# Conditioned transformer block: modulated norms, rotary attention, gated feed-forward

A Trainium2 kernel in Tile, and a series of changes to it. Each change is traced through the code, then its result is given.

The kernel first turns the condition into per-channel gains and shifts with two small matmul layers. For each batch it then normalises blocks of 512 rows, transposes them on the tensor engine, and projects them to `qT`, `kT` and `v`, rotating the first two. Attention runs over 64 units of 128 query rows and four heads; the scores of the next unit are interleaved with the transposes and weighted sums of the current one, and `project` writes the residual tiles `x1` one query row-block late. The feed-forward pass normalises `x1`, applies a gated layer, adds the result in place and stores each block. Tile orders all instructions by the tiles they access, and a slot passes to the next tile of its tag only when every accessor of the old tile is finished.

## The inputs

The reference program's inputs, by name, type and shape:

~~~text
x: float32 [2, 2048, 512]
cond_1024: float32 [2, 512]
L0_cond_g1: float32 [512]
L0_cond_g2: float32 [512]
L0_cond_w_qkv: float32 [512, 1536]
L0_cond_b_qkv: float32 [1536]
L0_cond_w_ao: float32 [512, 512]
L0_cond_b_ao: float32 [512]
L0_cond_w_fc: float32 [512, 4096]
L0_cond_b_fc: float32 [4096]
L0_cond_w_fo: float32 [2048, 512]
L0_cond_b_fo: float32 [512]
L0_cond_w_t1: float32 [512, 1024]
L0_cond_b_t1: float32 [1024]
L0_cond_w_t2: float32 [512, 2048]
L0_cond_b_t2: float32 [2048]
~~~

## The kernel

This version passes the check below.

~~~python
import math
from contextlib import ExitStack
import numpy as np
import concourse.bass as bass
import concourse.tile as tile
from concourse import mybir
from concourse.masks import make_identity
from concourse._compat import with_exitstack
F32 = mybir.dt.float32
AF = mybir.ActivationFunctionType
ALU = mybir.AluOpType
AX = mybir.AxisListType
PSUM = bass.MemoryType.PSUM
P = 128
B, T, D, H = 2, 2048, 512, 16
HD = D // H
DFF = 4 * D
EPS = float(np.finfo(np.float32).eps)
KC = D // P
TB = 512
NB = T // TB
NT = TB // P
NKT = T // P
NG = D // P
NF = DFF // P
C_BQK = 0
C_G1 = C_BQK + 2 * KC
C_G2 = C_G1 + KC
C_BT1 = C_G2 + KC
C_BT2 = C_BT1 + 2 * KC
C_BFC = C_BT2 + 4 * KC
C_COND = C_BFC + 2 * NF
NCOL = C_COND + B * KC
@with_exitstack
def tile_cond_block(
    ctx: ExitStack,
    tc: tile.TileContext,
    x: bass.AP,
    cols: bass.AP,
    rows: bass.AP,
    w_qkv: bass.AP,
    w_ao: bass.AP,
    w_fc: bass.AP,
    w_fo: bass.AP,
    w_t1: bass.AP,
    w_t2: bass.AP,
    cos_t: bass.AP,
    sin_t: bass.AP,
    rot: bass.AP,
    out: bass.AP,
):
    nc = tc.nc
    mm = nc.tensor.matmul
    const = ctx.enter_context(tc.tile_pool(name="const", bufs=1))
    xq = ctx.enter_context(tc.tile_pool(name="xq", bufs=NB + 1))
    stat = ctx.enter_context(tc.tile_pool(name="stat", bufs=2))
    cv = const.tile([P, NCOL], F32, name="cv")
    nc.sync.dma_start(out=cv, in_=cols)
    ident = const.tile([P, P], F32, name="ident")
    make_identity(nc, ident)
    epsc = const.tile([P, 1], F32, name="epsc")
    nc.vector.memset(epsc, EPS)
    gain = const.tile([P, 2, B, KC], F32, name="gain")
    shift = const.tile([P, 2, B, KC], F32, name="shift")
    with tc.tile_pool(name="tw", bufs=1) as tw, tc.tile_pool(
        name="tps", bufs=1, space=PSUM
    ) as tps:
        wt1 = tw.tile([P, KC, 2 * D], F32, name="wt1")
        nc.sync.dma_start(out=wt1, in_=w_t1.rearrange("(k p) n -> p k n", p=P))
        wt2 = []
        for i in range(4):
            w = tw.tile([P, KC, D], F32, name=f"wt2_{i}")
            nc.sync.dma_start(
                out=w,
                in_=w_t2[:, i * D : (i + 1) * D].rearrange("(k p) n -> p k n", p=P),
            )
            wt2.append(w)
        cond = cv[:, C_COND : C_COND + B * KC].rearrange("p (k b) -> p k b", b=B)
        ps1 = tps.tile([P, 2 * KC, B], F32, name="ps1")
        for n in range(2 * KC):
            for k in range(KC):
                mm(
                    ps1[:, n, :],
                    wt1[:, k, n * P : (n + 1) * P],
                    cond[:, k, :],
                    start=(k == 0),
                    stop=(k == KC - 1),
                )
        t1 = tw.tile([P, 2 * KC, B], F32, name="t1")
        nc.vector.tensor_tensor(
            t1,
            ps1,
            cv[:, C_BT1 : C_BT1 + 2 * KC].unsqueeze(2).to_broadcast([P, 2 * KC, B]),
            ALU.add,
        )
        sg1 = tw.tile([P, KC, B], F32, name="sg1")
        nc.scalar.activation(sg1, t1[:, KC:, :], AF.Sigmoid)
        nc.vector.tensor_tensor(sg1, sg1, t1[:, KC:, :], ALU.mult)
        nc.vector.tensor_tensor(sg1, sg1, t1[:, :KC, :], ALU.mult)
        ps2 = tps.tile([P, 4 * KC, B], F32, name="ps2")
        for n in range(4 * KC):
            for k in range(KC):
                mm(
                    ps2[:, n, :],
                    wt2[n // KC][:, k, (n % KC) * P : (n % KC + 1) * P],
                    sg1[:, k, :],
                    start=(k == 0),
                    stop=(k == KC - 1),
                )
        t2 = tw.tile([P, 4 * KC, B], F32, name="t2")
        nc.vector.tensor_tensor(
            t2,
            ps2,
            cv[:, C_BT2 : C_BT2 + 4 * KC].unsqueeze(2).to_broadcast([P, 4 * KC, B]),
            ALU.add,
        )
        for n in range(2):
            g = cv[:, C_G1 + n * KC : C_G1 + (n + 1) * KC]
            for b in range(B):
                nc.vector.tensor_copy(
                    shift[:, n, b, :], t2[:, 2 * n * KC : (2 * n + 1) * KC, b]
                )
                nc.vector.scalar_tensor_tensor(
                    gain[:, n, b, :],
                    t2[:, (2 * n + 1) * KC : (2 * n + 2) * KC, b],
                    1.0,
                    g,
                    ALU.add,
                    ALU.mult,
                )
    wao = const.tile([P, KC, D], F32, name="wao")
    brow = const.tile([P, 3, D], F32, name="brow")
    rotm = const.tile([P, P], F32, name="rotm")
    def mean_square(dst, src, pool, name):
        junk = pool.tile([P, D], F32, tag="xn", name=name)
        nc.scalar.activation(junk, src, AF.Square, accum_out=dst)
    def rstd_of(dst, ss):
        nc.scalar.activation(dst, ss, AF.Sqrt, bias=epsc, scale=1.0 / D)
        nc.vector.reciprocal(dst, dst)
    def modulate(hT, xt, t, rstd, n, b, pool, pspool, name):
        xn = pool.tile([P, D], F32, tag="xn", name=f"xn_{name}")
        nc.vector.tensor_scalar(xn, xt[:, t, :], rstd, None, ALU.mult)
        pt = pspool.tile([P, KC, P], F32, tag="tr", name=f"pt_{name}")
        for c in range(KC):
            nc.tensor.transpose(pt[:, c, :], xn[:, c * P : (c + 1) * P], ident)
        for c in range(KC):
            dst = hT[c][:, t * P : (t + 1) * P]
            nc.vector.tensor_scalar(
                dst,
                pt[:, c, :],
                gain[:, n, b, c : c + 1],
                shift[:, n, b, c : c + 1],
                ALU.mult,
                ALU.add,
            )
    for b in range(B):
        x1 = []
        ss2 = stat.tile([P, NB * NT], F32, tag="ss2", name=f"ss2_{b}")
        with tc.tile_pool(name=f"qkv{b}", bufs=1) as qkvp:
            qT = [
                xq.tile([P, NG, TB], F32, tag="xq", name=f"qT_{b}_{j}") for j in range(NB)
            ]
            kT = [
                qkvp.tile([P, NG, TB], F32, name=f"kT_{b}_{j}") for j in range(NB)
            ]
            v = [qkvp.tile([P, NT, D], F32, name=f"v_{b}_{j}") for j in range(NB)]
            with tc.tile_pool(name=f"a1_{b}", bufs=1) as wp, tc.tile_pool(
                name=f"a2_{b}", bufs=2
            ) as ap, tc.tile_pool(name=f"a3_{b}", bufs=3) as ap3, tc.tile_pool(
                name=f"ah_{b}", bufs=6
            ) as hp, tc.tile_pool(name=f"aps_{b}", bufs=2, space=PSUM) as aps:
                wqkv = []
                for i in range(3):
                    w = wp.tile([P, KC, D], F32, name=f"wqkv_{b}_{i}")
                    nc.sync.dma_start(
                        out=w,
                        in_=w_qkv[:, i * D : (i + 1) * D].rearrange(
                            "(k p) n -> p k n", p=P
                        ),
                    )
                    wqkv.append(w)
                    if b == 0 and i == 0:
                        nc.sync.dma_start(out=rotm, in_=rot)
                        nc.sync.dma_start(out=brow, in_=rows.partition_broadcast(P))
                x_b, hTs, tabs, rstds = {}, {}, {}, {}
                def start_block(j):
                    xt = ap.tile([P, NT, D], F32, tag="x", name=f"x_{b}_{j}")
                    nc.sync.dma_start(
                        out=xt,
                        in_=x[b, j * TB : (j + 1) * TB, :].rearrange(
                            "(t p) d -> p t d", p=P
                        ),
                    )
                    x_b[j] = xt
                    ct = ap.tile([P, TB], F32, tag="cos", name=f"cos_{b}_{j}")
                    nc.sync.dma_start(out=ct, in_=cos_t[:, j * TB : (j + 1) * TB])
                    st = ap.tile([P, TB], F32, tag="sin", name=f"sin_{b}_{j}")
                    nc.sync.dma_start(out=st, in_=sin_t[:, j * TB : (j + 1) * TB])
                    tabs[j] = (ct, st)
                    ss = stat.tile([P, NT], F32, tag="ss", name=f"ss_{b}_{j}")
                    for t in range(NT):
                        mean_square(
                            ss[:, t : t + 1], x_b[j][:, t, :], ap3, f"sq_{b}_{j}_{t}"
                        )
                    rstds[j] = stat.tile([P, NT], F32, tag="rs", name=f"rs_{b}_{j}")
                    rstd_of(rstds[j], ss)
                    hTs[j] = [
                        hp.tile([P, TB], F32, tag="hT", name=f"hT_{b}_{j}_{c}")
                        for c in range(KC)
                    ]
                def norm_tile(j, t):
                    modulate(
                        hTs[j],
                        x_b[j],
                        t,
                        rstds[j][:, t : t + 1],
                        0,
                        b,
                        ap3,
                        aps,
                        f"a_{b}_{j}_{t}",
                    )
                def rotate(j, n, qs):
                    ct, st = tabs[j]
                    pr = aps.tile([P, TB], F32, tag="pr", name=f"pr_{b}_{j}_{n}")
                    mm(pr, rotm, qs, start=True, stop=True)
                    tt = ap.tile([P, TB], F32, tag="tt", name=f"tt_{b}_{j}_{n}")
                    nc.vector.tensor_tensor(tt, pr, st, ALU.mult)
                    nc.gpsimd.tensor_tensor(qs, qs, ct, ALU.mult)
                    dst = (qT if n < NG else kT)[j][:, n % NG, :]
                    nc.vector.tensor_tensor(dst, qs, tt, ALU.add)
                start_block(0)
                for t in range(NT):
                    norm_tile(0, t)
                for j in range(NB):
                    hT = hTs[j]
                    pend = None
                    for n in range(2 * NG):
                        pq = aps.tile([P, TB], F32, tag="pq", name=f"pq_{b}_{j}_{n}")
                        for k in range(KC):
                            mm(
                                pq,
                                wqkv[n // NG][:, k, (n % NG) * P : (n % NG + 1) * P],
                                hT[k],
                                start=(k == 0),
                                stop=(k == KC - 1),
                            )
                        qs = ap3.tile([P, TB], F32, tag="qs", name=f"qs_{b}_{j}_{n}")
                        nc.scalar.activation(
                            qs, pq, AF.Identity, bias=cv[:, C_BQK + n : C_BQK + n + 1]
                        )
                        if pend is not None:
                            rotate(j, *pend)
                        pend = (n, qs)
                    for t in range(NT):
                        pv = aps.tile([P, D], F32, tag="pv", name=f"pv_{b}_{j}_{t}")
                        for k in range(KC):
                            mm(
                                pv,
                                hT[k][:, t * P : (t + 1) * P],
                                wqkv[2][:, k, :],
                                start=(k == 0),
                                stop=(k == KC - 1),
                            )
                        nc.vector.tensor_tensor(v[j][:, t, :], pv, brow[:, 0, :], ALU.add)
                        if t == 0:
                            rotate(j, *pend)
                            if j + 1 < NB:
                                start_block(j + 1)
                    if j + 1 < NB:
                        for t in range(NT):
                            norm_tile(j + 1, t)
            with tc.tile_pool(name=f"bs_{b}", bufs=8) as bs, tc.tile_pool(
                name=f"b4_{b}", bufs=4
            ) as bp4, tc.tile_pool(name=f"b2_{b}", bufs=2) as bp, tc.tile_pool(
                name=f"bps4_{b}", bufs=4, space=PSUM
            ) as ps4, tc.tile_pool(
                name=f"bps2_{b}", bufs=2, space=PSUM
            ) as ps2, tc.tile_pool(
                name=f"bps1_{b}", bufs=1, space=PSUM
            ) as ps1:
                if b == 0:
                    nc.sync.dma_start(
                        out=wao, in_=w_ao.rearrange("(k p) n -> p k n", p=P)
                    )
                scale = 1.0 / math.sqrt(HD)
                class Unit:
                    def __init__(self, qt, g):
                        self.qt, self.g, self.nm = qt, g, f"{b}_{qt}_{g}"
                        self.s = [
                            bs.tile([P, T], F32, tag="s", name=f"s_{self.nm}_{j}")
                            for j in range(4)
                        ]
                        self.pm = bp.tile([P, 4, NB], F32, tag="pm", name=f"pm_{self.nm}")
                    def scores(self, kb):
                        q, qs = qT[self.qt // NT], (self.qt % NT) * P
                        pps = []
                        for j in range(4):
                            r = slice(32 * j, 32 * j + 32)
                            pp = ps4.tile(
                                [P, TB], F32, tag="sc", name=f"sc_{self.nm}_{kb}_{j}"
                            )
                            mm(
                                pp,
                                q[r, self.g, qs : qs + P],
                                kT[kb][r, self.g, :],
                                start=True,
                                stop=True,
                            )
                            pps.append(pp)
                        for j, pp in enumerate(pps):
                            nc.vector.tensor_scalar(
                                self.s[j][:, kb * TB : (kb + 1) * TB],
                                pp,
                                scale,
                                None,
                                ALU.mult,
                                ALU.max,
                                accum_out=self.pm[:, j, kb : kb + 1],
                            )
                    def softmax(self):
                        nm = self.nm
                        negm = bp.tile([P, 4], F32, tag="negm", name=f"negm_{nm}")
                        nc.vector.tensor_reduce(negm, self.pm, AX.X, ALU.max, negate=True)
                        rs = bp.tile([P, 4], F32, tag="rs", name=f"rs_{nm}")
                        for j in range(4):
                            nc.scalar.activation(
                                self.s[j],
                                self.s[j],
                                AF.Exp,
                                bias=negm[:, j : j + 1],
                                accum_out=rs[:, j : j + 1],
                            )
                        nc.vector.reciprocal(rs, rs)
                        self.rb = bp.tile([P, 4, HD], F32, tag="rb", name=f"rb_{nm}")
                        nc.gpsimd.tensor_copy(
                            self.rb, rs.unsqueeze(2).to_broadcast([P, 4, HD])
                        )
                    def turn(self, kt):
                        tp = ps2.tile([P, 4, P], F32, tag="tp", name=f"tp_{self.nm}_{kt}")
                        for j in range(4):
                            nc.tensor.transpose(
                                tp[:, j, :], self.s[j][:, kt * P : (kt + 1) * P], ident
                            )
                        pt = bp4.tile([P, 4, P], F32, tag="pt", name=f"pt_{self.nm}_{kt}")
                        if kt < NKT // 2:
                            nc.scalar.copy(pt, tp)
                        else:
                            nc.vector.tensor_copy(pt, tp)
                        return pt
                    def weigh(self, kt, pt):
                        if kt == 0:
                            self.po = ps1.tile([P, P], F32, tag="po", name=f"po_{self.nm}")
                        for j in range(4):
                            h0 = (4 * self.g + j) * HD
                            mm(
                                self.po[32 * j : 32 * j + 32, :],
                                v[kt // NT][:, kt % NT, h0 : h0 + HD],
                                pt[:, j, :],
                                start=(kt == 0),
                                stop=(kt == NKT - 1),
                            )
                    def spread(self):
                        pr = ps1.tile([P, P], F32, tag="pm", name=f"pr_{self.nm}")
                        mm(
                            pr,
                            self.rb.rearrange("p j d -> p (j d)"),
                            ident,
                            start=True,
                            stop=True,
                        )
                        self.rt = bp.tile([P, P], F32, tag="rt", name=f"rt_{self.nm}")
                        nc.scalar.copy(self.rt, pr)
                    def finish(self):
                        nc.vector.tensor_tensor(
                            attnTs[self.qt][:, self.g, :], self.po, self.rt, ALU.mult
                        )
                def project(qt):
                    j, t = divmod(qt, NT)
                    py = ps1.tile([P, D], F32, tag="pm", name=f"py_{b}_{qt}")
                    for c in range(KC):
                        mm(
                            py,
                            attnTs[qt][:, c, :],
                            wao[:, c, :],
                            start=(c == 0),
                            stop=(c == KC - 1),
                        )
                    if t == 0:
                        x1.append(xq.tile([P, NT, D], F32, tag="xq", name=f"x1_{b}_{j}"))
                    xt = x1[j][:, t, :]
                    nc.vector.tensor_tensor(xt, py, xrs[qt], ALU.add)
                    nc.scalar.activation(
                        xrs[qt], xt, AF.Square, accum_out=ss2[:, qt : qt + 1]
                    )
                attnTs, xrs = {}, {}
                units = [(qt, g) for qt in range(NKT) for g in range(NG)]
                cur = Unit(*units[0])
                for kb in range(NB):
                    cur.scores(kb)
                cur.softmax()
                prev = None
                for i, (qt, g) in enumerate(units):
                    if g == 0:
                        attnTs[qt] = bp.tile(
                            [P, NG, P], F32, tag="attnT", name=f"attnT_{b}_{qt}"
                        )
                        xr = bp.tile([P, D], F32, tag="xr", name=f"xr_{b}_{qt}")
                        nc.sync.dma_start(out=xr, in_=x[b, qt * P : (qt + 1) * P, :])
                        nc.gpsimd.tensor_tensor(xr, xr, brow[:, 1, :], ALU.add)
                        xrs[qt] = xr
                    nxt = Unit(*units[i + 1]) if i + 1 < len(units) else None
                    pend = None
                    for kt in range(NKT):
                        pt = cur.turn(kt)
                        if nxt is not None and kt % 2 == 0 and kt < 2 * NB:
                            nxt.scores(kt // 2)
                        if pend is not None:
                            cur.weigh(*pend)
                        pend = (kt, pt)
                        if kt == 1:
                            cur.spread()
                        if kt == 4 and g == 0 and qt > 0:
                            project(qt - 1)
                        if nxt is not None and kt == 2 * NB - 1:
                            nxt.softmax()
                    cur.weigh(*pend)
                    cur.finish()
                    cur = nxt
                project(NKT - 1)
        with tc.tile_pool(name=f"c1_{b}", bufs=1) as wp, tc.tile_pool(
            name=f"c2_{b}", bufs=2
        ) as cp, tc.tile_pool(
            name=f"ch_{b}", bufs=6
        ) as hp, tc.tile_pool(name=f"cu_{b}", bufs=NF + 1) as up, tc.tile_pool(
            name=f"cps_{b}", bufs=2, space=PSUM
        ) as cps:
            wfc, wfo = {}, []
            for i in range(4):
                for i2 in (i, 4 + i):
                    w = wp.tile([P, KC, D], F32, name=f"wfc_{b}_{i2}")
                    nc.sync.dma_start(
                        out=w,
                        in_=w_fc[:, i2 * D : (i2 + 1) * D].rearrange(
                            "(k p) n -> p k n", p=P
                        ),
                    )
                    wfc[i2] = w
            for i in range(4):
                w = wp.tile([P, KC, D], F32, name=f"wfo_{b}_{i}")
                nc.sync.dma_start(
                    out=w,
                    in_=w_fo[i * D : (i + 1) * D, :].rearrange("(k p) n -> p k n", p=P),
                )
                wfo.append(w)
            rstd2 = stat.tile([P, NB * NT], F32, tag="rs2", name=f"rs2_{b}")
            rstd_of(rstd2, ss2)
            hTs = {}
            def norm_tile2(j, t):
                if t == 0:
                    hTs[j] = [
                        hp.tile([P, TB], F32, tag="hT", name=f"gT_{b}_{j}_{c}")
                        for c in range(KC)
                    ]
                i = j * NT + t
                modulate(
                    hTs[j], x1[j], t, rstd2[:, i : i + 1], 1, b, cp, cps, f"c_{b}_{i}"
                )
                nc.gpsimd.tensor_tensor(
                    x1[j][:, t, :], x1[j][:, t, :], brow[:, 2, :], ALU.add
                )
            for t in range(NT):
                norm_tile2(0, t)
            for j in range(NB):
                hT = hTs[j]
                us = []
                for f in range(NF):
                    pa = cps.tile([P, TB], F32, tag="pa", name=f"pa_{b}_{j}_{f}")
                    pg = cps.tile([P, TB], F32, tag="pg", name=f"pg_{b}_{j}_{f}")
                    for pd, w in ((pg, wfc[4 + f // 4]), (pa, wfc[f // 4])):
                        for k in range(KC):
                            mm(
                                pd,
                                w[:, k, (f % 4) * P : (f % 4 + 1) * P],
                                hT[k],
                                start=(k == 0),
                                stop=(k == KC - 1),
                            )
                    ba = cv[:, C_BFC + f : C_BFC + f + 1]
                    bg = cv[:, C_BFC + NF + f : C_BFC + NF + f + 1]
                    sg = cp.tile([P, TB], F32, tag="sg", name=f"sg_{b}_{j}_{f}")
                    nc.scalar.activation(sg, pg, AF.Sigmoid, bias=bg)
                    nc.vector.scalar_tensor_tensor(sg, pg, bg, sg, ALU.add, ALU.mult)
                    u = up.tile([P, TB], F32, tag="u", name=f"u_{b}_{j}_{f}")
                    nc.vector.scalar_tensor_tensor(u, pa, ba, sg, ALU.add, ALU.mult)
                    us.append(u)
                for t in range(NT):
                    po = cps.tile([P, D], F32, tag="tr", name=f"pf_{b}_{j}_{t}")
                    for f in range(NF):
                        mm(
                            po,
                            us[f][:, t * P : (t + 1) * P],
                            wfo[f // 4][:, f % 4, :],
                            start=(f == 0),
                            stop=(f == NF - 1),
                        )
                    nc.vector.tensor_tensor(
                        x1[j][:, t, :], po, x1[j][:, t, :], ALU.add
                    )
                    if j + 1 < NB:
                        norm_tile2(j + 1, t)
                nc.sync.dma_start(
                    out=out[b, j * TB : (j + 1) * TB, :].rearrange(
                        "(t p) d -> p t d", p=P
                    ),
                    in_=x1[j],
                )
def _rope_tables():
    f32 = np.float32
    inv = f32(1.0) / np.power(f32(10000.0), np.arange(0, HD, 2, dtype=f32) / f32(HD))
    ang = np.arange(T, dtype=f32)[:, None] * inv[None, :].astype(f32)
    chan = (np.arange(P) % HD) // 2
    rot = np.zeros((P, P), f32)
    i = np.arange(0, P, 2)
    rot[i + 1, i] = -1.0
    rot[i, i + 1] = 1.0
    cos, sin = (np.ascontiguousarray(f(ang).astype(f32).T[chan]) for f in (np.cos, np.sin))
    return cos, sin, rot
def kernel(**inputs):
    import concourse.bacc as _bacc
    from concourse.bass_utils import run_bass_kernel_spmd as _run
    w = {k.removeprefix("L0_cond_"): np.ascontiguousarray(v) for k, v in inputs.items()}
    def chunks(v):
        return v.reshape(-1, P).T
    cond = w["cond_1024"].T.reshape(KC, P, B).transpose(1, 0, 2).reshape(P, KC * B)
    cols = np.concatenate(
        [
            chunks(w["b_qkv"][: 2 * D]),
            chunks(w["g1"]),
            chunks(w["g2"]),
            chunks(w["b_t1"]),
            chunks(w["b_t2"]),
            chunks(w["b_fc"]),
            cond,
        ],
        axis=1,
    )
    rows = np.stack([w["b_qkv"][2 * D :], w["b_ao"], w["b_fo"]])
    cos, sin, rot = _rope_tables()
    given = {
        "x": w["x"],
        "cols": cols,
        "rows": rows,
        "w_qkv": w["w_qkv"],
        "w_ao": w["w_ao"],
        "w_fc": w["w_fc"],
        "w_fo": w["w_fo"],
        "w_t1": w["w_t1"],
        "w_t2": w["w_t2"],
        "cos": cos,
        "sin": sin,
        "rot": rot,
    }
    nc = _bacc.Bacc("TRN2", target_bir_lowering=False, num_devices=1)
    arrays, args = {}, []
    for name, a in given.items():
        a = np.ascontiguousarray(a)
        arrays[f"in_{name}_dram"] = a
        args.append(
            nc.dram_tensor(
                f"in_{name}_dram", a.shape, mybir.dt.from_np(a.dtype), kind="ExternalInput"
            ).ap()
        )
    args.append(nc.dram_tensor("out_0_dram", (B, T, D), F32, kind="ExternalOutput").ap())
    with tile.TileContext(nc) as tc:
        tile_cond_block(tc, *args)
    r = _run(nc, [arrays], core_ids=[0])
    return r.results[0]["out_0_dram"]
~~~

## The check

Each version is built for the chip and then run in the instruction-level simulator with its race detector on. The run must end, and the outputs must be finite and agree with the reference within bounds. A version can fail by a data race (a PSUM bank conflict among them), a semaphore race, a deadlock, NaN or inf, wrong values, a read of memory that it has not written, or a refusal by the build. The simulator fills memory that was never written with NaN and refuses most reads of bytes that still belong to an earlier tile. Tile gives a tile its slot at its first write; tiles of one tag take their slots in the order in which the code first writes them, while other ready work may be reordered; a deadlock over slots is found when the kernel is built.

## Change 1, to the kernel above

~~~diff
--- before.py
+++ after.py
@@ -134,9 +134,16 @@
     def mean_square(dst, src, pool, name):
         junk = pool.tile([P, D], F32, tag="xn", name=name)
         nc.scalar.activation(junk, src, AF.Square, accum_out=dst)
-    def rstd_of(dst, ss):
-        nc.scalar.activation(dst, ss, AF.Sqrt, bias=epsc, scale=1.0 / D)
+    def rstd_of(dst, ss, name):
+        n = ss.shape[1]
+        ms = stat.tile([P, n], F32, tag=f"ms{n}", name=f"ms_{name}")
+        nc.vector.tensor_scalar(ms, ss, 1.0 / D, EPS, ALU.mult, ALU.add)
+        nc.scalar.activation(dst, ms, AF.Sqrt)
         nc.vector.reciprocal(dst, dst)
+        nc.vector.tensor_tensor(ms, ms, dst, ALU.mult)
+        nc.vector.tensor_tensor(ms, ms, dst, ALU.mult)
+        nc.vector.tensor_scalar(ms, ms, -0.5, 1.5, ALU.mult, ALU.add)
+        nc.vector.tensor_tensor(dst, dst, ms, ALU.mult)
     def modulate(hT, xt, t, rstd, n, b, pool, pspool, name):
         xn = pool.tile([P, D], F32, tag="xn", name=f"xn_{name}")
         nc.vector.tensor_scalar(xn, xt[:, t, :], rstd, None, ALU.mult)
@@ -203,7 +210,7 @@
                             ss[:, t : t + 1], x_b[j][:, t, :], ap3, f"sq_{b}_{j}_{t}"
                         )
                     rstds[j] = stat.tile([P, NT], F32, tag="rs", name=f"rs_{b}_{j}")
-                    rstd_of(rstds[j], ss)
+                    rstd_of(rstds[j], ss, f"a_{b}_{j}")
                     hTs[j] = [
                         hp.tile([P, TB], F32, tag="hT", name=f"hT_{b}_{j}_{c}")
                         for c in range(KC)
@@ -454,7 +461,7 @@
                 )
                 wfo.append(w)
             rstd2 = stat.tile([P, NB * NT], F32, tag="rs2", name=f"rs2_{b}")
-            rstd_of(rstd2, ss2)
+            rstd_of(rstd2, ss2, f"c_{b}")
             hTs = {}
             def norm_tile2(j, t):
                 if t == 0:
~~~

`rstd_of` now forms the mean square plus `EPS` in a `stat` tile `ms`, takes `AF.Sqrt` and the reciprocal, then refines `dst` with four vector instructions. Two things are to be checked: whether `ms` still holds the mean square plus `EPS` when the refinement multiplies it by `dst` twice, and whether the `ms4` and `ms16` slots fit in SBUF beside the pools open in each phase.

`ms` is written by `nc.vector.tensor_scalar(ms, ss, 1.0 / D, EPS, ALU.mult, ALU.add)`. The `AF.Sqrt` line only reads it, and the reciprocal works in place on `dst`. With v the stored value and y the reciprocal root, the two products therefore give v·y and v·y². The next line makes 1.5 − 0.5·v·y², and the last multiplies y by it, a Newton step towards the same root. Each tag has two slots; the third `ms4` waits only for the first one's last multiply, which needs nothing from a later block.

An `ms4` tile is 16 bytes per partition, 32 when rounded up, and an `ms16` tile is 64, so two slots of each add 192 bytes. `const`, `xq` and `stat` held 15,840 + 40,960 + 384 = 57,184. On top stand 143,360 bytes in projection, 149,760 in attention and 153,600 in feed-forward; the conditioning pools need under 50,000. The largest sum becomes 210,976. The Trainium skill's SBUF page leaves about 208 KiB, 212,992 bytes, so every phase fits.

Verdict: it passes the check.

Result: the version passed the check.

## Change 2, to the kernel above

~~~diff
--- before.py
+++ after.py
@@ -390,8 +390,9 @@
                         x1.append(xq.tile([P, NT, D], F32, tag="xq", name=f"x1_{b}_{j}"))
                     xt = x1[j][:, t, :]
                     nc.vector.tensor_tensor(xt, py, xrs[qt], ALU.add)
+                    junk = bp.tile([P, D], F32, tag="sq", name=f"sq2_{b}_{qt}")
                     nc.scalar.activation(
-                        xrs[qt], xt, AF.Square, accum_out=ss2[:, qt : qt + 1]
+                        junk, xt, AF.Square, accum_out=ss2[:, qt : qt + 1]
                     )
                 attnTs, xrs = {}, {}
                 units = [(qt, g) for qt in range(NKT) for g in range(NG)]
@@ -430,7 +431,7 @@
                 project(NKT - 1)
         with tc.tile_pool(name=f"c1_{b}", bufs=1) as wp, tc.tile_pool(
             name=f"c2_{b}", bufs=2
-        ) as cp, tc.tile_pool(
+        ) as cp, tc.tile_pool(name=f"c3_{b}", bufs=3) as cp3, tc.tile_pool(
             name=f"ch_{b}", bufs=6
         ) as hp, tc.tile_pool(name=f"cu_{b}", bufs=NF + 1) as up, tc.tile_pool(
             name=f"cps_{b}", bufs=2, space=PSUM
@@ -464,7 +465,7 @@
                     ]
                 i = j * NT + t
                 modulate(
-                    hTs[j], x1[j], t, rstd2[:, i : i + 1], 1, b, cp, cps, f"c_{b}_{i}"
+                    hTs[j], x1[j], t, rstd2[:, i : i + 1], 1, b, cp3, cps, f"c_{b}_{i}"
                 )
                 nc.gpsimd.tensor_tensor(
                     x1[j][:, t, :], x1[j][:, t, :], brow[:, 2, :], ALU.add
~~~

The squares in `project` go to a new `bp` tile `junk` instead of `xrs[qt]`, and `norm_tile2` takes its `xn` tiles from a new three-slot pool `cp3`. Two things are to be checked: whether the attention pools fit in SBUF with the two `sq` slots added to `bp`, and whether the feed-forward pools fit in SBUF with three `xn` slots in `cp3`.

In attention the open pools are `const`, `xq` and `stat` with 57,184 bytes per partition, `kT` and `v` with 65,536, eight `s` slots with 65,536, and four `pt` slots with 8,192. One set of `bp` tiles was 5,248 bytes and becomes 7,296 with `sq`, so two sets take 14,592. The sum is 211,040. The Trainium skill's SBUF page leaves about 208 KiB, 212,992 bytes, so these pools fit. `junk` is never read, so its slot is free once the activation has written it, and `ss2` still gets its sum through `accum_out`.

In feed-forward the weights take 98,304 bytes, `hT` 12,288 and the 17 `u` slots 34,816. `cp` keeps only `sg`, 4,096, and `cp3` holds three `xn` slots, 6,144. With the 57,184 of the long-lived pools the sum is 212,832, which still fits in about 208 KiB. Each `xn` is still written by one `tensor_scalar` and read by four transposes; the third slot only lets one more wait its turn.

Verdict: it passes the check.

Result: the version passed the check.

## Change 3, on top of change 1

~~~diff
--- before.py
+++ after.py
@@ -58,8 +58,6 @@
     nc.sync.dma_start(out=cv, in_=cols)
     ident = const.tile([P, P], F32, name="ident")
     make_identity(nc, ident)
-    epsc = const.tile([P, 1], F32, name="epsc")
-    nc.vector.memset(epsc, EPS)
     gain = const.tile([P, 2, B, KC], F32, name="gain")
     shift = const.tile([P, 2, B, KC], F32, name="shift")
     with tc.tile_pool(name="tw", bufs=1) as tw, tc.tile_pool(
~~~

The constant tile `epsc` and the `memset` that fills it with `EPS` are removed. Two things are to be checked: whether no remaining instruction takes `epsc` as an operand, and whether `EPS` enters `ms` ahead of `AF.Sqrt` in `rstd_of` for both `ss` and `ss2`.

In the version it starts from, `rstd_of` calls `nc.scalar.activation(dst, ms, AF.Sqrt)` with no `bias` operand. The other activations with a `bias` take columns of `cv` (`AF.Identity` in the projections, `bg` in the gate) or `negm` in `AF.Exp`; the `AF.Square` calls and the sigmoid on `t1` pass none. The name `epsc` therefore stood only in its own allocation and in the `memset`, and both lines go together. No instruction loses an operand, and the `const` pool becomes smaller.

The added constant comes from the immediate in `nc.vector.tensor_scalar(ms, ss, 1.0 / D, EPS, ALU.mult, ALU.add)`, where `EPS` is the module's Python float. Both callers go through that line: `rstd_of(rstds[j], ss, f"a_{b}_{j}")` with 4 columns and `rstd_of(rstd2, ss2, f"c_{b}")` with 16. All columns are filled first, by the four `mean_square` calls of a block and by the 16 `project` calls of a batch. The argument of the root is thus the mean square plus `EPS`, above zero, in both norms.

Verdict: it passes the check.

Result: the version passed the check.

## Change 4, on top of change 2

~~~diff
--- before.py
+++ after.py
@@ -52,7 +52,7 @@
     nc = tc.nc
     mm = nc.tensor.matmul
     const = ctx.enter_context(tc.tile_pool(name="const", bufs=1))
-    xq = ctx.enter_context(tc.tile_pool(name="xq", bufs=NB + 1))
+    xq = ctx.enter_context(tc.tile_pool(name="xq", bufs=NB))
     stat = ctx.enter_context(tc.tile_pool(name="stat", bufs=2))
     cv = const.tile([P, NCOL], F32, name="cv")
     nc.sync.dma_start(out=cv, in_=cols)
@@ -465,7 +465,7 @@
                     ]
                 i = j * NT + t
                 modulate(
-                    hTs[j], x1[j], t, rstd2[:, i : i + 1], 1, b, cp3, cps, f"c_{b}_{i}"
+                    hTs[j], x1[j], t, rstd2[:, i : i + 1], 1, b, cp, cps, f"c_{b}_{i}"
                 )
                 nc.gpsimd.tensor_tensor(
                     x1[j][:, t, :], x1[j][:, t, :], brow[:, 2, :], ALU.add
~~~

The `xq` pool goes from `NB + 1` slots to `NB`, and `norm_tile2` takes its `xn` tiles from `cp` again, leaving `cp3` without tiles. Two things are to be checked: whether the first write of `x1[0]` in `project` can get an `xq` slot without waiting on a `qT` reader queued behind it, and whether two `xn` slots in `cp` suffice for `modulate`.

The four `qT` tiles of batch 0 now fill every `xq` slot. `project(0)` is called in unit (1,0) at `kt == 4`, while `scores` still reads `qT[0]` for units up to (3,3) and the other three for later ones. The add into `xt` waits for a slot, so `py` keeps the one `pm` slot of `ps1`. `spread` of unit (1,1) needs that slot; without its `rt`, `finish` cannot free the one `po` slot. `weigh` of (1,2) cannot start, its four `pt` and then both `tp` slots fill, and its four `s` tiles stay live. With the four of (1,3), all eight `s` slots are held, so `scores` of (2,0) stops before its remaining reads of `qT[0]`. The circle is closed.

An `xn` tile in `cp` is written once and read by four transposes into a `tr` tile, which vector instructions drain into `hT`. The third `xn` waits only for transposes ahead of it, so two slots suffice there. The build already stops in attention.

Verdict: it deadlocks.

Result: the version deadlocked.

~~~text
DeadlockException: Deadlock detected!
Tile xr_0_2_3090 (needed by I-3091, InstDMACopy from kernel.py::410) is waiting for a slot of tag 'xr' of pool 'b2_0' (bufs=2); all of that tag's slots are held by xr_0_0_1113, xr_0_1_2097.
Tile x1_0_0_2202 (needed by I-2203, InstTensorTensor from kernel.py::392) is waiting for a slot of tag 'xq' of pool 'xq' (bufs=4); all of that tag's slots are held by qT_0_0_214, qT_0_1_215, qT_0_2_216, qT_0_3_217.
Tile pr_0_1_1_2390 (needed by I-2391, InstMatmult from kernel.py::365) is waiting for a slot of tag 'pm' of pool 'bps1_0' (bufs=1); all of that tag's slots are held by py_0_0_2197.
Tile po_0_1_2_2630 (needed by I-2631, InstMatmult from kernel.py::356) is waiting for a slot of tag 'po' of pool 'bps1_0' (bufs=1); all of that tag's slots are held by po_0_1_1_2385.
[cut]
~~~

## Change 5, to the kernel above

~~~diff
--- before.py
+++ after.py
@@ -52,7 +52,7 @@
     nc = tc.nc
     mm = nc.tensor.matmul
     const = ctx.enter_context(tc.tile_pool(name="const", bufs=1))
-    xq = ctx.enter_context(tc.tile_pool(name="xq", bufs=NB + 1))
+    xq = ctx.enter_context(tc.tile_pool(name="xq", bufs=NB))
     stat = ctx.enter_context(tc.tile_pool(name="stat", bufs=2))
     cv = const.tile([P, NCOL], F32, name="cv")
     nc.sync.dma_start(out=cv, in_=cols)
~~~

The `xq` pool, which holds the `qT` and `x1` tiles, goes from `NB + 1` slots to `NB`. Two things are to be checked: whether the `qT` tiles of the second batch get slots only after the output DMAs have read `x1`, and whether every `qT` read that must free a slot for `x1[0]` can run before `project(0)` writes that tile.

A slot stays held until every accessor of its tile is done, and the last reader of `x1[j]` is the DMA with `in_=x1[j]`. With four slots, each `qT` of batch 1 is first written after such a DMA. The feed-forward pass of batch 0 reads nothing of batch 1, so that wait makes no circle.

In batch 0 the four `qT` tiles take all four slots. `project(0)` falls in unit (1,0) at `kt == 4`, but `qT[0]` has readers in `scores` up to unit (3,3). So `nc.vector.tensor_tensor(xt, py, xrs[qt], ALU.add)` waits, holding `py` in the one `pm` slot of `ps1`. `spread` of (1,1) waits for that slot, `finish` of (1,1) waits for `rt`, and the one `po` slot stays held. `weigh` of (1,2) is blocked; four `pt` and two `tp` slots fill, and its four `s` tiles are kept. Those of (1,3) take the other four, so `scores` of (2,0) has no `s` slot, and the reads that would release `qT[0]` never run.

Verdict: it deadlocks.

Result: the version deadlocked.

~~~text
DeadlockException: Deadlock detected!
Tile xr_0_2_3089 (needed by I-3090, InstDMACopy from kernel.py::409) is waiting for a slot of tag 'xr' of pool 'b2_0' (bufs=2); all of that tag's slots are held by xr_0_0_1113, xr_0_1_2097.
Tile x1_0_0_2202 (needed by I-2203, InstTensorTensor from kernel.py::392) is waiting for a slot of tag 'xq' of pool 'xq' (bufs=4); all of that tag's slots are held by qT_0_0_214, qT_0_1_215, qT_0_2_216, qT_0_3_217.
Tile pr_0_1_1_2389 (needed by I-2390, InstMatmult from kernel.py::365) is waiting for a slot of tag 'pm' of pool 'bps1_0' (bufs=1); all of that tag's slots are held by py_0_0_2197.
Tile po_0_1_2_2629 (needed by I-2630, InstMatmult from kernel.py::356) is waiting for a slot of tag 'po' of pool 'bps1_0' (bufs=1); all of that tag's slots are held by po_0_1_1_2384.
[cut]
~~~
